# Graph attention layer followed by a top-2 mixture of experts

A Trainium2 kernel in raw Bass, and a series of changes to it. Each change is traced through the code, then its result is given.

The kernel projects node features into `z_table`, runs graph attention over edges, then gates, applies two experts per node and normalises the sum. The attention part walks `VISITS` pairs of edge group and node tile inside a loop of `npass` passes. Pool copies indices into `idx_ring` and gathers rows into the eight slots of `ring`. The vector engine builds one-hot blocks `S`, scores and messages, the scalar engine copies `ST` and takes exponentials, and PE transposes `S`, fetches destination terms and sums messages into `psM`. Each engine issues its stages through `pipeline` with fixed lags, and counting semaphores such as `b_msg`, `b_sum` and `b_acc` order the engines visit by visit.

## The inputs

The reference program's inputs, by name, type and shape:

~~~text
x: float32 [6250, 256]
src: int32 [206250]
dst: int32 [206250]
L0_gnn_W: float32 [4, 256, 64]
L0_gnn_a_src: float32 [4, 64]
L0_gnn_a_dst: float32 [4, 64]
L0_ffn_gate_w: float32 [256, 16]
L0_ffn_gate_b: float32 [16]
L0_ffn_w1: float32 [16, 256, 512]
L0_ffn_b1: float32 [16, 512]
L0_ffn_w2: float32 [16, 512, 256]
L0_ffn_b2: float32 [16, 256]
L0_ffn_gamma: float32 [256]
L0_ffn_beta: float32 [256]
~~~

## The kernel

This version passes the check below. Parts that the changes do not touch are left out, as marked.

~~~python
from contextlib import ExitStack
import concourse.bass as bass
from concourse import mybir
F32 = mybir.dt.float32
I32 = mybir.dt.int32
ALU = mybir.AluOpType
ACT = mybir.ActivationFunctionType
AX = mybir.AxisListType
RMAX = bass.bass_isa.ReduceOp.max
P = 128
G = 4
RING = 8
SLOPE = 0.01
EPS = 1e-5
LEVEL = 64.0
DECIDED = 1e-28
PASSES_MAX = 4096
FAR = 1e30
TINY = 1e-30
PAD_DST = 1 << 20
def pipeline(eng, count, unroll, head, stages):
    last = max(lag for _, lag in stages)
    head = -(-head // unroll) * unroll
    rounds = (count - head) // unroll
    def peeled(i):
        for stage, lag in stages:
            if 0 <= i - lag < count:
                stage(i - lag, (i - lag) % unroll, (i - lag) // unroll)
    for i in range(head):
        peeled(i)
    with eng.Fori(0, rounds) as r:
        for u in range(unroll):
            for stage, lag in stages:
                at = head + u - lag
                stage(r * unroll + at, at % unroll, r + at // unroll)
    for i in range(head + rounds * unroll, count + last):
        peeled(i)
def early(item, depth):
    return isinstance(item, int) and item < depth
def gnn_moe_kernel(nc, x, src, dst, W, a_src, a_dst, gate_w, gate_b, w1, b1, w2, b2, gamma, beta, out):
    N, D = x.shape
    E = src.shape[0]
    HEADS, _, DH = W.shape
    EXPERTS, _, F = w1.shape
    TOP = 2
    NT = -(-N // P)
    REST = N - (NT - 1) * P
    KD = D // P
    FC = F // P
    ROW = D + HEADS
    CHUNKS = -(-E // P)
    GROUPS = -(-CHUNKS // G)
    assert GROUPS * G * P > E
    FULL = E // (G * P)
    VISITS = FULL + NT
    BLOCKS = -(-CHUNKS // P)
    FULL_CHUNKS = E // P
    TILES = (N * TOP + EXPERTS * (P - 1)) // P
    NE = NT * EXPERTS
    z_table = nc.dram_tensor("z_table", [NT * P, ROW], F32).ap()
    slot_rows = nc.dram_tensor("slot_rows", [TILES * P, D], F32).ap()
    expert_rows = nc.dram_tensor("expert_rows", [TILES * P, D], F32).ap()
    whole = ExitStack()
    def sem(name):
        return whole.enter_context(nc.semaphore(name))
    def sb(ctx, name, shape, dt=F32):
        return ctx.enter_context(nc.sbuf_tensor(name, shape, dt))
    def ps(ctx, name, shape=(P, 512)):
        return ctx.enter_context(nc.psum_tensor(name, list(shape), F32))
    def over(ap, shape):
        return ap.to_broadcast(shape)
    with whole:
# ... lines 73 to 100 left out
        def stepper(eng, semaphore):
            count = [0]
            def step(instruction):
                count[0] += 1
                instruction.then_inc(semaphore, 1)
                eng.wait_ge(semaphore, count[0])
            return step
# ... lines 108 to 116 left out
        with ExitStack() as ctx:
# ... lines 118 to 136 left out
            EB = [(k, b) for k in range(2) for b in range(0, BLOCKS, 4)]
            @block.sync
            def _(sp):
                half = (NT - 1) // 2
                sp.dma_start(xs[:, 0:half, :], x[0:half * P].rearrange("(t p) c -> p t c", p=P)).then_inc(a_x[0], 16)
                sp.dma_start(xs[:, half:NT - 1, :], x[half * P:(NT - 1) * P].rearrange("(t p) c -> p t c", p=P)).then_inc(a_x[0], 16)
                for c in range(KD):
                    sp.dma_start(wcat[:, c, 0:D].rearrange("p (h d) -> p h d", h=HEADS),
                                 W[:, c * P:(c + 1) * P, :].rearrange("h p d -> p h d")).then_inc(a_w, 16)
                sp.wait_ge(a_padded, 1)
                sp.dma_start(xs[0:REST, NT - 1, :], x[(NT - 1) * P:N]).then_inc(a_x[1], 16)
                def store(t, s, r):
                    sp.wait_ge(a_z, t + 1)
                    sp.dma_start(z_table[bass.ds(t * P, P), :], z_out[:, s, :]).then_inc(a_store[s], 16)
                pipeline(sp, NT, 2, 2, [(store, 0)])
                for s in range(2):
                    sp.wait_ge(a_store[s], 16 * len(range(s, NT, 2)))
# ... lines 154 to 187 left out
            @block.gpsimd
            def _(pool):
                nc.gpsimd.memset(xs[:, NT - 1, :], 0.0).then_inc(a_padded, 1)
                nc.gpsimd.memset(src_raw[:, BLOCKS - 1, :], 0).then_inc(a_padded, 1)
                nc.gpsimd.memset(dst_raw[:, BLOCKS - 1, :], PAD_DST).then_inc(a_padded, 1)
                nc.gpsimd.memset(ident[:, :], 0.0).then_inc(a_identz, 1)
                nc.gpsimd.memset(ones[:, :], 1.0).then_inc(a_const, 1)
                nc.gpsimd.memset(eps_col[:, :], EPS).then_inc(a_const, 1)
                nc.gpsimd.iota(iota_i[:, :], [[1, 512]], base=0, channel_multiplier=0).then_inc(a_const, 1)
                nc.gpsimd.iota(iota_pi[:, :], [[1, 1]], base=0, channel_multiplier=1).then_inc(a_const, 1)
                pool.wait_ge(a_identz, 1)
                nc.gpsimd.affine_select(out=ident[:, :], in_=ident[:, :], compare_op=ALU.not_equal, fill=1.0,
                                        base=0, pattern=[[-1, P]], channel_multiplier=1).then_inc(a_const, 1)
            @block.vector
            def _(dve):
# ... lines 203 to 218 left out
                def tile_stats(t, s, r):
                    nc.vector.bn_stats(stats[:, bass.ds(t, 1), :].rearrange("p o s -> p (o s)"),
                                       xs[:, bass.ds(t, 1), :].rearrange("p o c -> p (o c)")).then_inc(a_stats, 1)
# ... lines 222 to 247 left out
                step(nc.vector.scalar_tensor_tensor(out=thr[:, 2:3], in0=iota_p[:, :], scalar=1.0, in1=thr[:, 1:2], op0=ALU.add, op1=ALU.add))
                nc.vector.tensor_scalar(below[:, 0, 0:VISITS], iota_f[:, 0:VISITS], thr[:, 2:3], None, ALU.is_ge).then_inc(a_ge, 1)
                nc.vector.tensor_scalar(below[:, 1, 0:GROUPS], iota_f[:, 0:GROUPS], thr[:, 1:2], None, ALU.is_gt).then_inc(a_ge, 1)
                dve.wait_ge(a_cnt, 2)
# ... lines 252 to 260 left out
            def _(pe):
                pe.wait_ge(a_const, 5)
                pe.wait_ge(a_rows, 16 * 5)
                for i, (lo, hi) in enumerate(((0, 2 * D), (2 * D, 4 * D), (4 * D, 4 * D + EXPERTS))):
                    nc.tensor.matmul(psA[i][:, 0:hi - lo], ones[0:1, :], rows[0:1, lo:hi], start=True, stop=True).then_inc(a_rows_ps, 1)
                def transpose(t, s, r):
                    pe.wait_ge(a_xn, t + 1)
                    if not early(t, 2):
                        pe.wait_ge(a_xT, t - 1)
                    for c in range(KD):
                        last = nc.tensor.transpose(psT[s][:, c * P:(c + 1) * P], xn[:, s, c * P:(c + 1) * P], ident[:, :])
                    last.then_inc(a_xT_ps, 1)
                def project(t, s, r):
                    pe.wait_ge(a_xT, t + 1)
                    if not early(t, 2):
                        pe.wait_ge(a_z, t - 1)
                    for c in range(KD):
                        last = nc.tensor.matmul(psZ[s][:, 0:D + 2 * HEADS], xnT[:, s, c * P:(c + 1) * P], wcat[:, c, :],
                                                start=c == 0, stop=c == KD - 1)
                    last.then_inc(a_z_ps, 1)
                pipeline(pe, NT, 2, 3, [(transpose, 0), (project, 1)])
                pe.wait_ge(a_edge_f, 2)
                pe.wait_ge(a_rows_sb, 3)
                for n, (k, b) in enumerate(EB):
                    if n >= 4:
                        pe.wait_ge(a_edge_sb, n - 3)
                    for j in range(min(4, BLOCKS - b)):
                        last = nc.tensor.transpose(psA[n % 4][:, j * P:(j + 1) * P], edge_f[:, k, b + j, :], ident[:, :])
                    last.then_inc(a_edge_ps, 1)
                pe.wait_ge(a_last_f, 1)
                pe.wait_ge(a_xT, NT)
                nc.tensor.matmul(psT[0][:, 0:FULL], ones[0:1, :], last_f[0:1, :], start=True, stop=True).then_inc(a_last_ps, 1)
                pe.wait_ge(a_ge, 2)
                nc.tensor.matmul(psT[0][:, 0:VISITS], ones[0:NT, :], below[0:NT, 0, 0:VISITS], start=True, stop=True).then_inc(a_cnt, 1)
                nc.tensor.matmul(psT[1][:, 0:GROUPS], ones[0:NT, :], below[0:NT, 1, 0:GROUPS], start=True, stop=True).then_inc(a_cnt, 1)
        b_zero = sem("b_zero"); b_fill = sem("b_fill"); b_vstep = sem("b_vstep")
# ... lines 297 to 303 left out
        SH = 2 * HEADS
        SR = 8
        with ExitStack() as ctx:
# ... lines 307 to 318 left out
            S = sb(ctx, "S", [P, SR, G, P])
            ST = sb(ctx, "ST", [P, 2, G * P])
# ... lines 321 to 327 left out
            def _(sp):
                sp.wait_ge(b_zero, 1)
                sp.dma_start(slot_rows.rearrange("(j p) c -> p j c", p=P),
                             over(zeros[:, :].unsqueeze(1), [P, TILES, D])).then_inc(b_fill, 16)
                sp.wait_ge(b_passes, 1)
                npass = sp.value_load(npass_i[0:1, 0:1], min_val=1, max_val=PASSES_MAX)
                with sp.Fori(0, npass) as k:
                    def relay(g, s, r):
                        sp.wait_ge(b_landed[s], 16 * G * (k * len(range(s, GROUPS, RING)) + r + 1))
                        sp.nop().then_inc(b_group, 1)
                    pipeline(sp, GROUPS, RING, 0, [(relay, 0)])
                sp.wait_ge(b_fill, 16)
            @block.gpsimd
            def _(pool):
                nc.gpsimd.memset(zeros[:, :], 0.0).then_inc(b_zero, 1)
                pool.wait_ge(b_spread, 1)
                nc.gpsimd.partition_all_reduce(spread_all[:, :], spread[:, 0:SH], P, RMAX).then_inc(b_all, 1)
                pool.wait_ge(b_passes, 1)
                npass = pool.value_load(npass_i[0:1, 0:1], min_val=1, max_val=PASSES_MAX)
                with pool.Fori(0, npass) as k:
                    def fetch_idx(g, s, r):
                        done = pool.value_load(group_free[0:1, bass.ds(g, 1)], min_val=0, max_val=VISITS)
                        pool.wait_ge(b_msg, k * VISITS + done)
                        pool.sem_inc(b_apart, 1)
                        nc.gpsimd.tensor_copy(idx_ring[:, s, :], src_idx[:, bass.ds(g * G, G)]).then_inc(b_idx, 1)
                    def gather(g, s, r):
                        pool.wait_ge(b_idx, k * GROUPS + g + 1)
                        pool.sem_inc(b_apart, 1)
                        for c in range(G):
                            nc.gpsimd.indirect_dma_start(ring[:, s, c, :], None, z_table,
                                                         bass.IndirectOffsetOnAxis(ap=idx_ring[:, s, c:c + 1], axis=0)
                                                         ).then_inc(b_landed[s], 16)
                    pipeline(pool, GROUPS, RING, 1, [(fetch_idx, 0), (gather, 1)])
            @block.vector
            def _(dve):
                step = stepper(dve, b_vstep)
                step(nc.vector.tensor_reduce(spread[:, 0:HEADS], esed[:, :, 0:HEADS].rearrange("p t h -> p h t"), AX.X, ALU.max))
                step(nc.vector.tensor_reduce(spread[:, SH:SH + HEADS], esed[:, :, 0:HEADS].rearrange("p t h -> p h t"), AX.X, ALU.min))
                nc.vector.tensor_scalar(spread[:, HEADS:SH], spread[:, SH:SH + HEADS], -1.0, None, ALU.mult).then_inc(b_spread, 1)
                step(nc.vector.memset(acc[:, :, :], 0.0))
                step(nc.vector.tensor_copy(nodes[:, :, 0:HEADS], esed[:, :, HEADS:SH]))
                dve.wait_ge(b_all, 1)
                step(nc.vector.tensor_copy(level[:, :], spread_all[:, 0:HEADS]))
                step(nc.vector.tensor_tensor(spread[:, SH + HEADS:2 * SH], spread_all[:, 0:HEADS], spread_all[:, HEADS:SH], ALU.add))
                step(nc.vector.tensor_reduce(npass_f[:, 0:1], spread[:, SH + HEADS:2 * SH], AX.X, ALU.max))
                step(nc.vector.tensor_scalar(npass_f[:, 1:2], npass_f[:, 0:1], 1.0 / LEVEL, 1.0, ALU.mult, ALU.add))
                nc.vector.tensor_scalar(npass_i[:, :], npass_f[:, 1:2], float(PASSES_MAX), None, ALU.min).then_inc(b_passes, 1)
                dve.wait_ge(b_passes, 1)
                npass = dve.value_load(npass_i[0:1, 0:1], min_val=1, max_val=PASSES_MAX)
                with dve.Fori(0, npass) as k:
                    PASS_STEPS = 5
                    made = [0]
                    def pass_step(instruction):
                        made[0] += 1
                        instruction.then_inc(b_pstep, 1)
                        dve.wait_ge(b_pstep, k * PASS_STEPS + made[0])
                    den = acc[:, :, D:ROW]
                    pass_step(nc.vector.tensor_scalar(decided[:, :, :], den, DECIDED, None, ALU.is_ge))
                    pass_step(nc.vector.tensor_tensor(pass_tmp[:, :, :], esed[:, :, HEADS:SH],
                                                      over(level[:, :].unsqueeze(1), [P, NT, HEADS]), ALU.add))
                    pass_step(nc.vector.scalar_tensor_tensor(out=pass_tmp[:, :, :], in0=pass_tmp[:, :, :], scalar=SLOPE,
                                                             in1=pass_tmp[:, :, :], op0=ALU.mult, op1=ALU.max))
                    pass_step(nc.vector.scalar_tensor_tensor(out=nodes[:, :, HEADS:SH], in0=decided[:, :, :], scalar=FAR,
                                                             in1=pass_tmp[:, :, :], op0=ALU.mult, op1=ALU.add))
                    pass_step(nc.vector.tensor_scalar(level[:, :], level[:, :], LEVEL, None, ALU.subtract))
                    for h in range(HEADS):
                        nc.vector.tensor_tensor(acc[:, :, h * DH:(h + 1) * DH], acc[:, :, h * DH:(h + 1) * DH],
                                                       over(decided[:, :, h:h + 1], [P, NT, DH]), ALU.mult)
                    assert made[0] == PASS_STEPS
                    nc.vector.tensor_tensor(den, den, decided[:, :, :], ALU.mult).then_inc(b_nodes, 1)
                    dve.wait_ge(b_nodes, k + 1)
                    dve.sem_inc(b_apart, 1)
                    base = k * VISITS
                    def locate(v, s, r):
                        group = dve.value_load(visit_group[0:1, bass.ds(v, 1)], min_val=0, max_val=GROUPS - 1)
                        nc.vector.tensor_scalar(loc[:, s, :], dst_col[:, bass.ds(group * G, G)],
                                                visit_base[:, bass.ds(v, 1)], None, ALU.subtract).then_inc(b_loc, 1)
                    def one_hot(v, s, r):
                        dve.wait_ge(b_loc, base + v + 1)
                        if not early(v, SR):
                            dve.wait_ge(b_sum, base + v - SR + 1)
                        nc.vector.tensor_tensor(S[:, s, :, :], over(iota_f[:, 0:P].unsqueeze(1), [P, G, P]),
                                                over(loc[:, s, :].unsqueeze(2), [P, G, P]), ALU.is_equal).then_inc(b_S, 1)
                    def e_add(v, s, r):
                        group = dve.value_load(visit_group[0:1, bass.ds(v, 1)], min_val=0, max_val=GROUPS - 1)
                        slot = dve.value_load(visit_slot[0:1, bass.ds(v, 1)], min_val=0, max_val=RING - 1)
                        dve.wait_ge(b_dest, base + v + 1)
                        dve.wait_ge(b_group, k * GROUPS + group + 1)
                        dest = psE[s % 2][:, 0:G * SH].rearrange("p (g c) -> p g c", g=G)
                        nc.vector.tensor_tensor(earg[:, s % 4, 0, :].rearrange("p (g h) -> p g h", g=G),
                                                ring[:, bass.ds(slot, 1), :, D:ROW].rearrange("p o g h -> p (o g) h"),
                                                dest[:, :, 0:HEADS], ALU.add).then_inc(b_estep, 1)
                    def e_lrelu(v, s, r):
                        dve.wait_ge(b_estep, 3 * base + 3 * v + 1)
                        nc.vector.scalar_tensor_tensor(out=earg[:, s % 4, 1, :], in0=earg[:, s % 4, 0, :], scalar=SLOPE,
                                                       in1=earg[:, s % 4, 0, :], op0=ALU.mult, op1=ALU.max).then_inc(b_estep, 1)
                    def e_shift(v, s, r):
                        dve.wait_ge(b_estep, 3 * base + 3 * v + 2)
                        dest = psE[s % 2][:, 0:G * SH].rearrange("p (g c) -> p g c", g=G)
                        nc.vector.tensor_tensor(earg[:, s % 4, 2, :].rearrange("p (g h) -> p g h", g=G),
                                                earg[:, s % 4, 1, :].rearrange("p (g h) -> p g h", g=G),
                                                dest[:, :, HEADS:SH], ALU.subtract).then_inc(b_estep, 1)
                    def e_clamp(v, s, r):
                        dve.wait_ge(b_estep, 3 * base + 3 * v + 3)
                        nc.vector.tensor_scalar(earg[:, s % 4, 0, :], earg[:, s % 4, 2, :], 0.0, None, ALU.min).then_inc(b_arg, 1)
                    def message(v, s, r):
                        slot = dve.value_load(visit_slot[0:1, bass.ds(v, 1)], min_val=0, max_val=RING - 1)
                        dve.wait_ge(b_p, base + v + 1)
                        nc.vector.tensor_tensor(msg[:, s % 4, :, 0:D].rearrange("p g (h d) -> p g h d", h=HEADS),
                                                ring[:, bass.ds(slot, 1), :, 0:D].rearrange("p o g (h d) -> p (o g) h d", h=HEADS),
                                                over(msg[:, s % 4, :, D:ROW].unsqueeze(3), [P, G, HEADS, DH]), ALU.mult).then_inc(b_msg, 1)
                    def accumulate(v, s, r):
                        tile = dve.value_load(visit_tile[0:1, bass.ds(v, 1)], min_val=0, max_val=NT - 1)
                        dve.wait_ge(b_sum, base + v + 1)
                        if not early(v, 1):
                            dve.wait_ge(b_acc, base + v)
                        at = acc[:, bass.ds(tile, 1), :].rearrange("p o c -> p (o c)")
                        nc.vector.tensor_tensor(at, at, psM[s % 2][:, 0:ROW], ALU.add).then_inc(b_acc, 1)
                    pipeline(dve, VISITS, SR, SR, [(locate, 0), (e_add, 2), (one_hot, 0), (e_lrelu, 2), (accumulate, 5),
                                                   (e_shift, 2), (message, 3), (e_clamp, 2)])
                    dve.wait_ge(b_acc, base + VISITS)
            @block.scalar
            def _(act):
                act.wait_ge(b_passes, 1)
                npass = act.value_load(npass_i[0:1, 0:1], min_val=1, max_val=PASSES_MAX)
                with act.Fori(0, npass) as k:
                    base = k * VISITS
                    def copy_ST(v, s, r):
                        act.wait_ge(b_ST_ps, base + v + 1)
                        if not early(v, 2):
                            act.wait_ge(b_dest, base + v - 1)
                        nc.scalar.copy(ST[:, s % 2, :], psT[s % 2][:, 0:G * P]).then_inc(b_ST, 1)
                    def exponent(v, s, r):
                        act.wait_ge(b_arg, base + v + 1)
                        if not early(v, 4):
                            act.wait_ge(b_sum, base + v - 3)
                        nc.scalar.activation(msg[:, s % 4, :, D:ROW], earg[:, s % 4, 0, :].rearrange("p (g h) -> p g h", g=G),
                                             ACT.Exp).then_inc(b_p, 1)
                    pipeline(act, VISITS, SR, 5, [(copy_ST, 0), (exponent, 2)])
            @block.tensor
            def _(pe):
                pe.wait_ge(b_passes, 1)
                npass = pe.value_load(npass_i[0:1, 0:1], min_val=1, max_val=PASSES_MAX)
                with pe.Fori(0, npass) as k:
                    base = k * VISITS
                    pe.wait_ge(b_nodes, k + 1)
                    def transpose(v, s, r):
                        pe.wait_ge(b_S, base + v + 1)
                        if not early(v, 2):
                            pe.wait_ge(b_ST, base + v - 1)
                        for c in range(G):
                            last = nc.tensor.transpose(psT[s % 2][:, c * P:(c + 1) * P], S[:, s, c, :], ident[:, :])
                        last.then_inc(b_ST_ps, 1)
                    def destination(v, s, r):
                        tile = pe.value_load(visit_tile[0:1, bass.ds(v, 1)], min_val=0, max_val=NT - 1)
                        pe.wait_ge(b_ST, base + v + 1)
                        if not early(v, 2):
                            pe.wait_ge(b_arg, base + v - 1)
                        for c in range(G):
                            last = nc.tensor.matmul(psE[s % 2][:, c * SH:(c + 1) * SH], ST[:, s % 2, c * P:(c + 1) * P],
                                                    nodes[:, bass.ds(tile, 1), :].rearrange("p o c -> p (o c)"),
                                                    start=True, stop=True)
                        last.then_inc(b_dest, 1)
                    def weigh(v, s, r):
                        pe.wait_ge(b_msg, base + v + 1)
                        if not early(v, 2):
                            pe.wait_ge(b_acc, base + v - 1)
                        for c in range(G):
                            last = nc.tensor.matmul(psM[s % 2][:, 0:ROW], S[:, s, c, :], msg[:, s % 4, c, :],
                                                    start=c == 0, stop=c == G - 1)
                        last.then_inc(b_sum, 1)
                    pipeline(pe, VISITS, SR, 5, [(transpose, 0), (destination, 1), (weigh, 3)])
        c_vstep = sem("c_vstep"); c_lstep = sem("c_lstep"); c_stats = sem("c_stats"); c_var = sem("c_var")
        c_root = sem("c_root"); c_gate = sem("c_gate"); c_xn = sem("c_xn"); c_xT_ps = sem("c_xT_ps")
        c_xT = sem("c_xT"); c_log_ps = sem("c_log_ps"); c_log = sem("c_log"); c_gap = sem("c_gap")
        c_exp = sem("c_exp"); c_strict = sem("c_strict"); c_taken = sem("c_taken"); c_rank = sem("c_rank")
        c_slots = sem("c_slots"); c_sent = sem("c_sent"); c_b1 = sem("c_b1"); c_b1_ps = sem("c_b1_ps")
# ... lines 505 to 511 left out
        with ExitStack() as ctx:
# ... lines 513 to 538 left out
            HALF = (NT + 1) // 2
# ... lines 540 to 543 left out
            def _(sp):
                for c in range(KD):
                    sp.dma_start(gate[:, c, :], gate_w[c * P:(c + 1) * P, :]).then_inc(c_gate, 16)
                sp.dma_start(b1_sb[:, :], b1.rearrange("e (c f) -> (e c) f", f=P)).then_inc(c_b1, 16)
                sp.dma_start(b2_sb[:, :], b2).then_inc(c_b2, 16)
                sp.wait_ge(c_b2, 16)
            @block.gpsimd
            def _(pool):
                nc.gpsimd.iota(reverse_i[:, :], [[-1, EXPERTS]], base=EXPERTS, channel_multiplier=0).then_inc(c_iota, 1)
                nc.gpsimd.memset(valid[:, :], 1.0).then_inc(c_valid, 1)
                pool.wait_ge(c_valid, 1)
                nc.gpsimd.affine_select(out=valid[:, NT - 1:NT], in_=valid[:, NT - 1:NT], compare_op=ALU.is_ge, fill=0.0,
                                        base=REST - 1, pattern=[[0, 1]], channel_multiplier=-1).then_inc(c_iota, 1)
                nc.gpsimd.affine_select(out=strict[:, :], in_=ones[:, :], compare_op=ALU.is_gt, fill=0.0,
                                        base=0, pattern=[[1, P]], channel_multiplier=-1).then_inc(c_strict, 1)
                pool.wait_ge(c_slots, 1)
                for t in range(NT):
                    n = P if t < NT - 1 else REST
                    for k in range(TOP):
                        nc.gpsimd.indirect_dma_start(slot_rows, bass.IndirectOffsetOnAxis(ap=slot_of[0:n, k, t:t + 1], axis=0),
                                                     acc[0:n, t, 0:D], None).then_inc(c_sent, 16)
                pool.wait_ge(c_sent, 16 * TOP * NT)
            @block.scalar
            def _(act):
                act.wait_ge(c_var, 1)
                nc.scalar.activation(rstd[:, :], ln_tmp[:, 0, :], ACT.Sqrt, bias=eps_col[:, 0:1]).then_inc(c_root, 1)
                def copy_xT(t, s, r):
                    act.wait_ge(c_xT_ps, t + 1)
                    if not early(t, 2):
                        act.wait_ge(c_log_ps, t - 1)
                    nc.scalar.copy(xnT[:, s, :], psT[s][:, 0:D]).then_inc(c_xT, 1)
                pipeline(act, NT, 2, 2, [(copy_xT, 0)])
                act.wait_ge(c_gap, 1)
                nc.scalar.activation(gap[:, 1, :], gap[:, 0, :], ACT.Exp).then_inc(c_exp, 1)
            @block.tensor
            def _(pe):
                pe.wait_ge(c_gate, 16 * KD)
                def transpose(t, s, r):
                    pe.wait_ge(c_xn, t + 1)
                    if not early(t, 2):
                        pe.wait_ge(c_xT, t - 1)
                    for c in range(KD):
                        last = nc.tensor.transpose(psT[s][:, c * P:(c + 1) * P], attn[:, s, c * P:(c + 1) * P], ident[:, :])
                    last.then_inc(c_xT_ps, 1)
                def logit(t, s, r):
                    pe.wait_ge(c_xT, t + 1)
                    if not early(t, 2):
                        pe.wait_ge(c_log, t - 1)
                    for c in range(KD):
                        last = nc.tensor.matmul(psL[s][:, 0:EXPERTS], xnT[:, s, c * P:(c + 1) * P], gate[:, c, :],
                                                start=c == 0, stop=c == KD - 1)
                    last.then_inc(c_log_ps, 1)
                pipeline(pe, NT, 2, 3, [(transpose, 0), (logit, 1)])
                pe.wait_ge(c_b1, 16)
                pe.wait_ge(c_xT, NT)
                nc.tensor.transpose(psT[0][:, 0:EXPERTS * FC], b1_sb[:, :], ident[0:EXPERTS * FC, 0:EXPERTS * FC]).then_inc(c_b1_ps, 1)
                pe.wait_ge(c_strict, 1)
                pe.wait_ge(c_taken, 1)
                for i, (lo, hi) in enumerate(((0, HALF), (HALF, NT))):
                    rhs = taken[:, lo:hi, :].rearrange("p t e -> p (t e)")
                    nc.tensor.matmul(psR[i][:, 0:(hi - lo) * EXPERTS], strict[:, :], rhs, start=True, stop=True).then_inc(c_rank, 1)
                    nc.tensor.matmul(psN[i][:, 0:(hi - lo) * EXPERTS], ones[:, :], rhs, start=True, stop=True).then_inc(c_rank, 1)
            @block.vector
            def _(dve):
                step = stepper(dve, c_vstep)
                step(nc.vector.tensor_scalar(rden[:, :, :], acc[:, :, D:ROW], TINY, None, ALU.max))
                step(nc.vector.reciprocal(rden[:, :, :], rden[:, :, :]))
                def residual(t, s, r):
                    nc.vector.tensor_tensor(attn[:, s, :].rearrange("p (h d) -> p h d", h=HEADS),
                                            acc[:, bass.ds(t, 1), 0:D].rearrange("p o (h d) -> p (o h) d", h=HEADS),
                                            over(rden[:, bass.ds(t, 1), :].rearrange("p o h -> p (o h)").unsqueeze(2), [P, HEADS, DH]),
                                            ALU.mult).then_inc(c_lstep, 1)
# ... lines 616 to 699 left out
        WR = 3
# ... lines 701 to 704 left out
        with ExitStack() as ctx:
# ... lines 706 to 718 left out
            def _(sp):
                def load(j, s, r):
                    e = sp.value_load(tile_expert[0:1, bass.ds(j, 1)], min_val=0, max_val=EXPERTS - 1)
                    if not early(j, 4):
                        sp.wait_ge(d_down, j - 3)
                    sp.dma_start(rows_sb[:, s, :], slot_rows[bass.ds(j * P, P), :]).then_inc(d_rows[s], 16)
                    sp.dma_start(w1_sb[:, s, :, :], w1_v[bass.ds(e * D, D), :].rearrange("(c p) f -> p c f", p=P)).then_inc(d_w[s], 16)
                    sp.dma_start(w2_sb[:, s, :, :], w2_v[bass.ds(e * F, F), :].rearrange("(c p) f -> p c f", p=P)).then_inc(d_w[s], 16)
                pipeline(sp, TILES, 4, 4, [(load, 0)])
            @block.gpsimd
            def _(pool):
                def store(j, s, r):
                    pool.wait_ge(d_y, j + 1)
                    nc.gpsimd.dma_start(expert_rows[bass.ds(j * P, P), :], y_sb[:, s, :]).then_inc(d_stored[s], 16)
                pipeline(pool, TILES, 4, 0, [(store, 0)])
                for s in range(4):
                    pool.wait_ge(d_stored[s], 16 * len(range(s, TILES, 4)))
            @block.tensor
            def _(pe):
                def transpose(j, s, r):
                    pe.wait_ge(d_rows[s], 16 * (r + 1))
                    if not early(j, 2):
                        pe.wait_ge(d_xT, j - 1)
                    for c in range(KD):
                        last = nc.tensor.transpose(psX[s % 2][:, c * P:(c + 1) * P], rows_sb[:, s, c * P:(c + 1) * P], ident[:, :])
                    last.then_inc(d_xT_ps, 1)
                def up(j, s, r):
                    pe.wait_ge(d_w[s], 32 * (r + 1))
                    pe.wait_ge(d_xT, j + 1)
                    if not early(j, 2):
                        pe.wait_ge(d_hid, j - 1)
                    for f in range(FC):
                        for c in range(KD):
                            last = nc.tensor.matmul(psH[s % 2][:, f * P:(f + 1) * P], w1_sb[:, s, c, f * P:(f + 1) * P],
                                                    xT[:, s, c, :], start=c == 0, stop=c == KD - 1)
                    last.then_inc(d_up, 1)
                def down(j, s, r):
                    pe.wait_ge(d_hid, j + 1)
                    if not early(j, 2):
                        pe.wait_ge(d_y, j - 1)
                    for f in range(FC):
                        last = nc.tensor.matmul(psY[s % 2][:, 0:D], hid[:, s, f, :], w2_sb[:, s, f, :],
                                                start=f == 0, stop=f == FC - 1)
                    last.then_inc(d_down, 1)
                pipeline(pe, TILES, 4, 4, [(transpose, 0), (up, 1), (down, 2)])
            @block.scalar
            def _(act):
                def relu(j, s, r):
                    e = act.value_load(tile_expert[0:1, bass.ds(j, 1)], min_val=0, max_val=EXPERTS - 1)
                    act.wait_ge(d_up, j + 1)
                    if not early(j, 4):
                        act.wait_ge(d_down, j - 3)
                    for f in range(FC):
                        last = nc.scalar.activation(hid[:, s, f, :], psH[s % 2][:, f * P:(f + 1) * P], ACT.Relu,
                                                    bias=b1T[:, bass.ds(e, 1), f:f + 1].rearrange("p o f -> p (o f)"))
                    last.then_inc(d_hid, 1)
                pipeline(act, TILES, 4, 4, [(relu, 0)])
            @block.vector
            def _(dve):
                def copy_xT(j, s, r):
                    dve.wait_ge(d_xT_ps, j + 1)
                    if not early(j, 4):
                        dve.wait_ge(d_up, j - 3)
                    nc.vector.tensor_copy(xT[:, s, :, :].rearrange("p c t -> p (c t)"), psX[s % 2][:, 0:D]).then_inc(d_xT, 1)
                def copy_y(j, s, r):
                    dve.wait_ge(d_down, j + 1)
                    if not early(j, 4):
                        dve.wait_ge(d_stored[s], 16 * r)
                    nc.vector.tensor_copy(y_sb[:, s, :], psY[s % 2][:, 0:D]).then_inc(d_y, 1)
                pipeline(dve, TILES, 4, 7, [(copy_xT, 0), (copy_y, 3)])
        ER = 8
        e_got = [sem(f"e_got{i}") for i in range(ER)]
        e_dT_ps = sem("e_dT_ps"); e_dT = sem("e_dT"); e_bias = sem("e_bias"); e_sum = sem("e_sum"); e_fin = sem("e_fin")
        e_dv = sem("e_dv"); e_var = sem("e_var"); e_root = sem("e_root"); e_apart = sem("e_apart"); e_y = sem("e_y")
        e_out = [sem(f"e_out{i}") for i in range(ER)]
        with ExitStack() as ctx:
            got = sb(ctx, "got", [P, ER, TOP, D])
            denseT = sb(ctx, "denseT", [EXPERTS, 2, P])
            dcol = sb(ctx, "dcol", [P, 2, EXPERTS])
            y = sb(ctx, "y", [P, ER, D])
            mv = sb(ctx, "mv", [P, ER, 12])
            psD = [ps(ctx, f"psDe{i}") for i in range(2)]
            psB = [ps(ctx, f"psBe{i}") for i in range(2)]
            block = ctx.enter_context(nc.Block())
            @block.gpsimd
            def _(pool):
                for t in range(NT):
                    n = P if t < NT - 1 else REST
                    if t >= ER:
                        pool.wait_ge(e_sum, 4 * (t - ER) + 3)
                    for k in range(TOP):
                        nc.gpsimd.indirect_dma_start(got[0:n, t % ER, k, :], None, expert_rows,
                                                     bass.IndirectOffsetOnAxis(ap=slot_of[0:n, k, t:t + 1], axis=0)
                                                     ).then_inc(e_got[t % ER], 16)
            @block.tensor
            def _(pe):
                def transpose(t, s, r):
                    pe.wait_ge(e_dv, t + 1)
                    if not early(t, 2):
                        pe.wait_ge(e_dT, t - 1)
                    nc.tensor.transpose(psD[s][0:EXPERTS, 0:P], dcol[:, s, :], ident[:, :]).then_inc(e_dT_ps, 1)
                def bias(t, s, r):
                    pe.wait_ge(e_dT, t + 1)
                    if not early(t, 2):
                        pe.wait_ge(e_sum, 4 * t - 5)
                    nc.tensor.matmul(psB[s][:, 0:D], denseT[:, s, :], b2_sb[:, :], start=True, stop=True).then_inc(e_bias, 1)
                pipeline(pe, NT, 2, 3, [(transpose, 0), (bias, 1)])
            @block.scalar
            def _(act):
                def copy_dT(t, s, r):
                    act.wait_ge(e_dT_ps, t + 1)
                    if not early(t, 2):
                        act.wait_ge(e_bias, t - 1)
                    nc.scalar.copy(denseT[:, s % 2, :], psD[s % 2][0:EXPERTS, 0:P]).then_inc(e_dT, 1)
                def root(t, s, r):
                    act.wait_ge(e_var, t + 1)
                    nc.scalar.activation(mv[:, s, 8:9], mv[:, s, 7:8], ACT.Sqrt, bias=eps_col[:, 0:1]).then_inc(e_root, 1)
                pipeline(act, NT, ER, 10, [(copy_dT, 0), (root, 2)])
            @block.vector
            def _(dve):
                def column(t, s, r):
                    if not early(t, 2):
                        dve.wait_ge(e_dT_ps, t - 1)
                    nc.vector.tensor_copy(dcol[:, s % 2, :], dense[:, bass.ds(t, 1), :].rearrange("p o e -> p (o e)")).then_inc(e_dv, 1)
                def combine(t, s, r):
                    dve.wait_ge(e_got[s], 16 * TOP * (r + 1))
                    dve.wait_ge(e_bias, t + 1)
                    if not early(t, ER):
                        dve.wait_ge(e_out[s], 16 * r)
                    base_row = acc[:, bass.ds(t, 1), 0:D].rearrange("p o c -> p (o c)")
                    nc.vector.scalar_tensor_tensor(out=y[:, s, :], in0=got[:, s, 0, :], scalar=share[:, 0, bass.ds(t, 1)],
                                                   in1=base_row, op0=ALU.mult, op1=ALU.add).then_inc(e_sum, 1)
                    dve.wait_ge(e_sum, 4 * t + 1)
                    nc.vector.scalar_tensor_tensor(out=y[:, s, :], in0=got[:, s, 1, :], scalar=share[:, 1, bass.ds(t, 1)],
                                                   in1=y[:, s, :], op0=ALU.mult, op1=ALU.add).then_inc(e_sum, 1)
                    dve.wait_ge(e_sum, 4 * t + 2)
                    nc.vector.tensor_tensor(y[:, s, :], y[:, s, :], psB[s % 2][:, 0:D], ALU.add).then_inc(e_sum, 1)
                    dve.wait_ge(e_sum, 4 * t + 3)
                    nc.vector.bn_stats(mv[:, s, 0:6], y[:, s, :]).then_inc(e_sum, 1)
                    dve.wait_ge(e_sum, 4 * t + 4)
                    dve.sem_inc(e_apart, 1)
                    nc.vector.bn_aggr(mv[:, s, 6:8], mv[:, s, 0:6]).then_inc(e_var, 1)
                def finish(t, s, r):
                    dve.wait_ge(e_root, t + 1)
                    nc.vector.reciprocal(mv[:, s, 9:10], mv[:, s, 8:9]).then_inc(e_fin, 1)
                    dve.wait_ge(e_fin, 4 * t + 1)
                    nc.vector.tensor_scalar(y[:, s, :], y[:, s, :], mv[:, s, 6:7], mv[:, s, 9:10],
                                            ALU.subtract, ALU.mult).then_inc(e_fin, 1)
                    dve.wait_ge(e_fin, 4 * t + 2)
                    nc.vector.tensor_tensor(y[:, s, :], y[:, s, :], rows_bc[:, 2 * D:3 * D], ALU.mult).then_inc(e_fin, 1)
                    dve.wait_ge(e_fin, 4 * t + 3)
                    nc.vector.tensor_tensor(y[:, s, :], y[:, s, :], rows_bc[:, 3 * D:4 * D], ALU.add).then_inc(e_fin, 1)
                    dve.wait_ge(e_fin, 4 * t + 4)
                    nc.vector.tensor_tensor(y[:, s, :], y[:, s, :], xs[:, bass.ds(t, 1), :].rearrange("p o c -> p (o c)"),
                                            ALU.add).then_inc(e_y, 1)
                pipeline(dve, NT, ER, 10, [(column, 0), (combine, 1), (finish, 2)])
            @block.sync
            def _(sp):
                def store(t, s, r):
                    sp.wait_ge(e_y, t + 1)
                    if isinstance(t, int) and t == NT - 1:
                        sp.dma_start(out[(NT - 1) * P:N, :], y[0:REST, s, :]).then_inc(e_out[s], 16)
                    else:
                        sp.dma_start(out[bass.ds(t * P, P), :], y[:, s, :]).then_inc(e_out[s], 16)
                pipeline(sp, NT, ER, 0, [(store, 0)])
                for s in range(ER):
                    sp.wait_ge(e_out[s], 16 * len(range(s, NT, ER)))
_INS = ['x', 'src', 'dst', 'L0_gnn_W', 'L0_gnn_a_src', 'L0_gnn_a_dst', 'L0_ffn_gate_w', 'L0_ffn_gate_b',
        'L0_ffn_w1', 'L0_ffn_b1', 'L0_ffn_w2', 'L0_ffn_b2', 'L0_ffn_gamma', 'L0_ffn_beta']
def kernel(**inputs):
# ... lines 889 to 894 left out
    for name in _INS:
        a = _np.ascontiguousarray(inputs[name])
        arrays[f"in_{name}_dram"] = a
        args.append(nc.dram_tensor(f"in_{name}_dram", a.shape, _mybir.dt.from_np(a.dtype), kind="ExternalInput").ap())
    out = nc.dram_tensor("out_0_dram", inputs["x"].shape, _mybir.dt.float32, kind="ExternalOutput").ap()
# ... lines 900 to 903 left out
~~~

## The check

Each version is built for the chip and then run in the instruction-level simulator with its race detector on. The run must end, and the outputs must be finite and agree with the reference within bounds. A version can fail by a data race (a PSUM bank conflict among them), a semaphore race, a deadlock, NaN or inf, wrong values, a read of memory that it has not written, or a refusal by the build. The simulator fills memory that was never written with NaN and refuses most reads of bytes that still belong to an earlier tile.

## Change 1, to the kernel above

~~~diff
--- before.py
+++ after.py
@@ -595,7 +595,6 @@
                     last.then_inc(c_log_ps, 1)
                 pipeline(pe, NT, 2, 3, [(transpose, 0), (logit, 1)])
                 pe.wait_ge(c_b1, 16)
-                pe.wait_ge(c_xT, NT)
                 nc.tensor.transpose(psT[0][:, 0:EXPERTS * FC], b1_sb[:, :], ident[0:EXPERTS * FC, 0:EXPERTS * FC]).then_inc(c_b1_ps, 1)
                 pe.wait_ge(c_strict, 1)
                 pe.wait_ge(c_taken, 1)
@@ -789,7 +788,7 @@
         ER = 8
         e_got = [sem(f"e_got{i}") for i in range(ER)]
         e_dT_ps = sem("e_dT_ps"); e_dT = sem("e_dT"); e_bias = sem("e_bias"); e_sum = sem("e_sum"); e_fin = sem("e_fin")
-        e_dv = sem("e_dv"); e_var = sem("e_var"); e_root = sem("e_root"); e_apart = sem("e_apart"); e_y = sem("e_y")
+        e_dv = sem("e_dv"); e_var = sem("e_var"); e_root = sem("e_root"); e_root0 = sem("e_root0"); e_y = sem("e_y")
         e_out = [sem(f"e_out{i}") for i in range(ER)]
         with ExitStack() as ctx:
             got = sb(ctx, "got", [P, ER, TOP, D])
@@ -855,8 +854,8 @@
                     nc.vector.tensor_tensor(y[:, s, :], y[:, s, :], psB[s % 2][:, 0:D], ALU.add).then_inc(e_sum, 1)
                     dve.wait_ge(e_sum, 4 * t + 3)
                     nc.vector.bn_stats(mv[:, s, 0:6], y[:, s, :]).then_inc(e_sum, 1)
+                    dve.wait_ge(e_root0, 1)
                     dve.wait_ge(e_sum, 4 * t + 4)
-                    dve.sem_inc(e_apart, 1)
                     nc.vector.bn_aggr(mv[:, s, 6:8], mv[:, s, 0:6]).then_inc(e_var, 1)
                 def finish(t, s, r):
                     dve.wait_ge(e_root, t + 1)
@@ -871,6 +870,7 @@
                     dve.wait_ge(e_fin, 4 * t + 4)
                     nc.vector.tensor_tensor(y[:, s, :], y[:, s, :], xs[:, bass.ds(t, 1), :].rearrange("p o c -> p (o c)"),
                                             ALU.add).then_inc(e_y, 1)
+                nc.vector.memset(mv[:, :, 11:12], 0.0).then_inc(e_root0, 1)
                 pipeline(dve, NT, ER, 10, [(column, 0), (combine, 1), (finish, 2)])
             @block.sync
             def _(sp):
~~~

The change drops the `c_xT` wait before the `b1_sb` transpose, and replaces the `e_apart` increment before `bn_aggr` with a wait on `e_root0`, which a new memset of `mv` raises. Two things are to be checked: whether every `copy_xT` read of `psT[0]` finishes before that transpose writes it, and whether `bn_aggr` starts only after `bn_stats` has written `mv[:, s, 0:6]`.

`copy_xT` reads `psT[s][:, 0:D]` and raises `c_xT` by one per tile, so `c_xT` reaches `NT` only with the last copy. On PE, `pipeline(pe, NT, 2, 3, [(transpose, 0), (logit, 1)])` ends with `i = NT`, where `logit(NT - 1)` executes `pe.wait_ge(c_xT, t + 1)`, which is `c_xT >= NT`. The `b1_sb` transpose is issued behind that logit's matmuls. The Trainium skill's page "TensorE: Matmul & The Clock Gate" says that matmuls start and complete in program order, and a transpose is a matmul. Its write of `psT[0]` therefore follows all `NT` reads.

Each `combine(t)` raises `e_sum` four times: three writes of `y`, then `bn_stats`. The value `4 * t + 4` is reached only by the `bn_stats` of tile `t`, and `dve.wait_ge(e_sum, 4 * t + 4)` still stands directly before `bn_aggr`.

The memset is issued ahead of the pipeline on the same queue and raises `e_root0` to 1, so the added wait is met for every tile. It writes column 11 of `mv`, while `combine`, `root` and `finish` use columns 0 to 9.

Verdict: it passes the check.

Result: the version passed the check.

## Change 2, to the kernel above

~~~diff
--- before.py
+++ after.py
@@ -347,7 +347,7 @@
                 with pool.Fori(0, npass) as k:
                     def fetch_idx(g, s, r):
                         done = pool.value_load(group_free[0:1, bass.ds(g, 1)], min_val=0, max_val=VISITS)
-                        pool.wait_ge(b_msg, k * VISITS + done)
+                        pool.wait_ge(b_msg, k * VISITS + done + 1)
                         pool.sem_inc(b_apart, 1)
                         nc.gpsimd.tensor_copy(idx_ring[:, s, :], src_idx[:, bass.ds(g * G, G)]).then_inc(b_idx, 1)
                     def gather(g, s, r):
@@ -364,7 +364,7 @@
                 step(nc.vector.tensor_reduce(spread[:, 0:HEADS], esed[:, :, 0:HEADS].rearrange("p t h -> p h t"), AX.X, ALU.max))
                 step(nc.vector.tensor_reduce(spread[:, SH:SH + HEADS], esed[:, :, 0:HEADS].rearrange("p t h -> p h t"), AX.X, ALU.min))
                 nc.vector.tensor_scalar(spread[:, HEADS:SH], spread[:, SH:SH + HEADS], -1.0, None, ALU.mult).then_inc(b_spread, 1)
-                step(nc.vector.memset(acc[:, :, :], 0.0))
+                nc.vector.memset(acc[:, :, :], 0.0).then_inc(b_msg, 1)
                 step(nc.vector.tensor_copy(nodes[:, :, 0:HEADS], esed[:, :, HEADS:SH]))
                 dve.wait_ge(b_all, 1)
                 step(nc.vector.tensor_copy(level[:, :], spread_all[:, 0:HEADS]))
@@ -489,7 +489,7 @@
                                                     start=True, stop=True)
                         last.then_inc(b_dest, 1)
                     def weigh(v, s, r):
-                        pe.wait_ge(b_msg, base + v + 1)
+                        pe.wait_ge(b_msg, base + v + 2)
                         if not early(v, 2):
                             pe.wait_ge(b_acc, base + v - 1)
                         for c in range(G):
~~~

The change makes the `acc` memset increment `b_msg` in place of its stepped wait, and raises the `b_msg` thresholds in `fetch_idx` and `weigh` by one. Two things are to be checked: whether the memset has finished before the pass loop first touches `acc`, and whether each raised threshold corresponds to the same `message` as before, in every pass.

The loop first touches `acc` in the `decided` comparison, which reads `den`. Between the memset and that read the vector engine runs five `step` instructions, from the `nodes` copy to the scaled `npass_f`, each waited for on `b_vstep`, and then the `npass_i` write, waited for on `b_passes`. Six waited vector instructions lie here, all behind the memset on the vector queue. `stepper` counts only its own calls, so its thresholds still match.

The memset runs once, outside the loop, and before every `message` on the same queue. After `n` messages `b_msg` is therefore `n + 1`, in every pass. `weigh(v)` asks for `base + v + 2`, which is `base + v + 1` messages, ending with `message(v)`. For the last visit this is `base + VISITS + 1`, exactly what the pass supplies.

`fetch_idx` asks for `k * VISITS + done + 1`, which is `k * VISITS + done` messages. With `k` and `done` both 0 the memset alone satisfies it, and that memset precedes `b_passes`.

Verdict: it passes the check.

Result: the version passed the check.

## Change 3, to the kernel above

~~~diff
--- before.py
+++ after.py
@@ -364,7 +364,7 @@
                 step(nc.vector.tensor_reduce(spread[:, 0:HEADS], esed[:, :, 0:HEADS].rearrange("p t h -> p h t"), AX.X, ALU.max))
                 step(nc.vector.tensor_reduce(spread[:, SH:SH + HEADS], esed[:, :, 0:HEADS].rearrange("p t h -> p h t"), AX.X, ALU.min))
                 nc.vector.tensor_scalar(spread[:, HEADS:SH], spread[:, SH:SH + HEADS], -1.0, None, ALU.mult).then_inc(b_spread, 1)
-                step(nc.vector.memset(acc[:, :, :], 0.0))
+                nc.vector.memset(acc[:, :, :], 0.0).then_inc(b_msg, 1)
                 step(nc.vector.tensor_copy(nodes[:, :, 0:HEADS], esed[:, :, HEADS:SH]))
                 dve.wait_ge(b_all, 1)
                 step(nc.vector.tensor_copy(level[:, :], spread_all[:, 0:HEADS]))
~~~

The change makes the `acc` memset increment `b_msg` in place of its stepped wait on `b_vstep`, with every `b_msg` threshold as printed. Two things are to be checked: whether the memset has finished before the pass loop first touches `acc`, and whether the thresholds in `weigh` and `fetch_idx` still imply that the `message` calls they depend on have finished.

Five `step` instructions, each waited for on `b_vstep`, and the `npass_i` write, waited for on `b_passes`, stand between the memset and the first read of `den`. The memset has finished by then.

The memset gives `b_msg` one count that belongs to no `message`. A `fetch_idx` threshold of `done` is thus reached after `done - 1` messages. Group 8 takes slot 0 of `idx_ring` from group 0. When the edges of group 0 all lie in one node tile, visit 0 is its only visit and `done` for group 8 is 1. The memset alone then admits the copy. Pool itself never waits for `b_landed[0]` here: the landing of group 0's gathers reaches Pool only through `relay`, `b_group`, `e_add` and `message(0)`. The copy overwrites indices that those gathers still read.

`weigh(v)` is also one message short. But `weigh(0)` lies behind `b_nodes` and behind `destination(2)`, whose `b_arg` wait needs `e_add(0)` and so group 0 landed. Pool's copy has none of those waits in front, so it can write `idx_ring` while group 0's gathers are still in flight.

Verdict: it fails with a data race.

Result: the version failed with a data race.

~~~text
RaceCondition: Single-core race (core 0)
WRITE(idx_ring) without proper synchronization with prior op READ(idx_ring) that updates b_landed0 to 16, but this WRITE only waited on b_landed0 >= 0.
Prior Instruction I-750 :  PL DMACopy out=[dt.float32@ring_set:[[8320, 128], [1, 260]]] in=[dt.float32@z_table_set:[[260, 6272], [1, 260]], dt.int32@idx_ring_set:[[32, 128], [1, 1]], R[Pool_last_index_748]] queue=qPoolDynamic mode=Copy oob_is_err=True cce_op=AluOpType.bypass single_packet=False ant_dge_precooked=False  update:S[b_landed0]+=16
Current Instruction I-966 :  PL TensorCopy out=[dt.int32@idx_ring_set:[[32, 128], [1, 4]]] in=[dt.int32@src_idx_set:R[Pool_tmp_969][[1664, 128], [1, 4]]]  update:S[b_idx]++1
~~~

## Change 4, on top of change 2

~~~diff
--- before.py
+++ after.py
@@ -489,7 +489,7 @@
                                                     start=True, stop=True)
                         last.then_inc(b_dest, 1)
                     def weigh(v, s, r):
-                        pe.wait_ge(b_msg, base + v + 2)
+                        pe.wait_ge(b_msg, base + v + 1)
                         if not early(v, 2):
                             pe.wait_ge(b_acc, base + v - 1)
                         for c in range(G):
~~~

The change returns the `b_msg` threshold in `weigh` to `base + v + 1`, while the `acc` memset still increments `b_msg` and `fetch_idx` keeps its raised threshold. Two things are to be checked: whether `fetch_idx` waits for the last `message` that reads the `ring` slot to be refilled, and whether `weigh(v)` starts only after `message(v)` has written `msg[:, s % 4]`.

The memset raises `b_msg` once before any message, so after `n` messages it holds `n + 1`. `fetch_idx` asks for `k * VISITS + done + 1`, hence `k * VISITS + done` finished messages. That is the count the group's `done` stands for, and `message` follows `e_add` on the vector queue, so both readers of the `ring` slot are covered.

`weigh(v)` asks for `base + v + 1`, which with the memset's count means `base + v` messages, ending before `message(v)`. In pass 0, `weigh(0)` asks for 1, and the memset alone supplies it.

What PE has waited for ahead of `weigh(0)` does not help. `transpose(3)` needs `one_hot(3)`, which the vector engine issues before `message(0)` in the same iteration. `destination(2)` needs `e_clamp(0)` and `copy_ST(2)`; the scalar queue issues `copy_ST(2)` immediately before `exponent(0)`. So nothing orders `exponent(0)`, which writes columns `D:ROW` of `msg[:, 0]`, or `message(0)`, which writes `0:D`, before the matmul that reads the whole row.

Verdict: it fails with a data race.

Result: the version failed with a data race.

~~~text
RaceCondition: Single-core race (core 0)
READ(msg) without proper synchronization with prior op WRITE(msg) which is Activation instruction #164, but this READ is only synchronized with Activation instructions through #163.
Prior Instruction I-3682 : ACT Activation wait:S[b_arg]>=R[Activation_tmp_3668] out=[dt.float32@msg_set+256:[[4160, 128], [260, 4], [1, 4]]] in=[dt.float32@earg_set:[[192, 128], [1, 16]], 0, 1, 0] func=ActivationFunctionType.Exp  update:S[b_p]++1
Current Instruction I-4027 :  PE Matmult wait:S[b_msg]>=R[PE_tmp_3935] out=[dt.float32@psMb0_set:[[512, 128], [1, 260]]] in=[dt.float32@msg_set:[[4160, 128], [1, 260]], dt.float32@S_set:[[4096, 128], [1, 128]]] start_tensor_calc=True stop_tensor_calc=False tile_size=(128, 128) tile_position=(0, 0) 
~~~
